# A change to a kernel

A Trainium2 kernel in raw Bass. Each change is traced through the code before it is run; then its result is given, and at the end why.

## The inputs

The reference program's inputs, by name, type and shape:

~~~text
L0_attn_x: float32 [4, 1024, 128]
L0_attn_Wq: float32 [1024, 128]
L0_attn_Wk: float32 [256, 128]
L0_attn_Wv: float32 [256, 128]
L0_attn_Wo: float32 [128, 1024]
L0_ffn_Wg: float32 [128, 8]
L0_ffn_W1: float32 [8, 128, 512]
L0_ffn_b1: float32 [8, 512]
L0_ffn_W2: float32 [8, 512, 128]
L0_ffn_b2: float32 [8, 128]
L0_c: float32 [4, 128]
L0_wmod: float32 [128, 768]
~~~

## The kernel

This version passes the check below. Parts that the changes do not touch are left out, as marked.

~~~python
from contextlib import ExitStack
import numpy as np
import concourse.bass as bass
from concourse import mybir
F32 = mybir.dt.float32
F32R = mybir.dt.float32r
BF16 = mybir.dt.bfloat16
I32 = mybir.dt.int32
U32 = mybir.dt.uint32
ALU = mybir.AluOpType
ACT = mybir.ActivationFunctionType
P = 128
BATCHES = 4
SEQ = 1024
HEADS, KV, D = 16, 4, 64
REP = HEADS // KV
SOFTCAP = 30.0
SCORE_SCALE = 1.0 / (D ** 0.5 * SOFTCAP)
EPS = 1e-5
EXPERTS, FF = 8, 512
FC = FF // P
TOKENS = BATCHES * SEQ
TILES = TOKENS // P
BATCH_TILES = SEQ // P
BLOCKS = TILES // 2
BT = 2 * P
CAP = TOKENS // EXPERTS
ST = CAP // P
HALF = P // 2
# ... lines 30 to 36 stand in the diff
def first(t):
# ... lines 38 to 45 stand in the diff
    ctx = ExitStack()
    with ctx:
        def sb(name, shape, dt=F32):
            return ctx.enter_context(nc.sbuf_tensor(name, shape, dt))
        def pb(name, shape):
            return ctx.enter_context(nc.psum_tensor(name, shape, F32))
        def sem(name):
            return ctx.enter_context(nc.semaphore(name))
# ... lines 54 to 62 stand in the diff
        PM = sb("PM", [P, PM_RING, 2 * REP * P])
        OU = sb("OU", [P, 4, REP * P])
        OH = sb("OH", [P, 2, 2, REP * P], F32R)
        OL = sb("OL", [P, 2, 2, REP * P], F32R)
        YT = sb("YT", [P, BT])
        SUMS = sb("SUMS", [P, REP * P])
# ... lines 69 to 74 stand in the diff
        WoH, WoL = sb("WoH", [P, 2 * REP, P], F32R), sb("WoL", [P, 2 * REP, P], F32R)
        Wg = sb("Wg", [P, EXPERTS])
        b1_col = sb("b1_col", [P, EXPERTS, FC])
# ... lines 78 to 84 left out
        at_first = RX[0:BATCHES, :, :].rearrange("b (j h) d -> b j (h d)", h=P // D)
# ... lines 86 to 88 left out
        XN = sb("XN", [P, BT])
        XF = sb("XF", [P, BT])
        XH, XL = sb("XH", [P, 2, BT], F32R), sb("XL", [P, 2, BT], F32R)
        stats1, mv1 = sb("stats1", [P, 2, 6]), sb("mv1", [P, TILES, 2])
        stats2, mv2 = sb("stats2", [P, 6]), sb("mv2", [P, TILES, 2])
        var1, rstd1 = sb("var1", [P, TILES]), sb("rstd1", [P, TILES])
        var2, rstd2 = sb("var2", [P, TILES]), sb("rstd2", [P, TILES])
        PAY = sb("PAY", [P, PAY_RING, ROW])
        h2T = sb("h2T", [P, P])
        logits, e8 = sb("logits", [P, TILES, 8]), sb("e8", [P, 8])
        top, top_at = sb("top", [P, TILES, 8]), sb("top_at", [P, TILES, 8], U32)
        neg_top, e_sum, gate = sb("neg_top", [P, TILES]), sb("e_sum", [P, TILES]), sb("gate", [P, TILES])
        onehot = sb("onehot", [P, TILES, EXPERTS], BF16)
        seen = sb("seen", [P, TILES + 1, EXPERTS], BF16)
        prod8 = sb("prod8", [P, EXPERTS])
        loc, slot, over = sb("loc", [P, TILES]), sb("slot", [P, TILES]), sb("over", [P, TILES])
        slot_i = sb("slot_i", [P, TILES], I32)
        zeros = sb("zeros", [P, P])
        ident = sb("ident", [P, P])
        before = sb("before", [P, P])
        earlier = YT[:, 0:P]
        earlier_b = sb("earlier_b", [P, P], BF16)
        ones_b = sb("ones_b", [P, P], BF16)
        ones32 = sb("ones32", [P, 32])
        neg_half = sb("neg_half", [P, 2])
        iota8i, iota8 = sb("iota8i", [P, EXPERTS], I32), sb("iota8", [P, EXPERTS])
# ... lines 115 to 129 stand in the diff
        own = pb("own", [P, 2, REP * P])
        turns = pb("turns", [P, 6, 512])
        x_in = [sem(f"x_in{b}") for b in range(BATCHES)]
        wk_in, wv_in, wq_in, c_in, wmod_in, wo_in, w1_in, b2_in, rest_in, mod_in = sems(
            "wk_in", "wv_in", "wq_in", "c_in", "wmod_in", "wo_in", "w1_in", "b2_in", "rest_in", "mod_in")
        mod_out, empty_in, row_rest_in = sems("mod_out", "empty_in", "row_rest_in")
        pay_out = [sem(f"pay_out{n}") for n in range(PAY_RING)]
        x1_out = [sem(f"x1_out{n}") for n in range(PAY_RING)]
        rows_in = [sem(f"rows_in{n}") for n in range(EXPERTS)]
        w2_in = [sem(f"w2_in{n}") for n in range(EXPERTS)]
        final_out = [sem(f"final_out{n}") for n in range(2)]
        consts, c_exped, c_plus, c_inverted, silu_done, columns_done, rows_done, mod_kept, sa_kept, ca_kept = sems(
            "consts", "c_exped", "c_plus", "c_inverted", "silu_done", "columns_done", "rows_done", "mod_kept", "sa_kept", "ca_kept")
        cb_kept, sign_done, size_done, gate_half, gates_kept, weights_h, weights_l = sems(
# ... lines 144 to 157 stand in the diff
            "wo_done", "yT_kept", "y_turned", "ga_done", "x1_done", "stats2_done", "mv2_done", "var2_done", "rstd2_done")
        n_done, m_done, h2_done, h2_turned, h2_kept, logits_done, l_kept, top_done, at_done, neg_done = sems(
            "n_done", "m_done", "h2_done", "h2_turned", "h2_kept", "logits_done", "l_kept", "top_done", "at_done", "neg_done")
        one_done, seen_done, e_done, gate_done, g_done, placed, loc_done, slot_done, over_done, slot_i_done, id_done = sems(
            "one_done", "seen_done", "e_done", "gate_done", "g_done", "placed", "loc_done", "slot_done", "over_done",
            "slot_i_done", "id_done")
        rows_turned, xTH_kept, xTL_kept, w1H_kept, w1L_kept, up_done, relu_done, down_done, b2_added, g_scaled, x_added = sems(
            "rows_turned", "xTH_kept", "xTL_kept", "w1H_kept", "w1L_kept", "up_done", "relu_done", "down_done", "b2_added",
            "g_scaled", "x_added")
        stage_q = w_stage[:, 0:HEADS * D]
        stage_k = w_stage[:, HEADS * D:(HEADS + KV) * D]
        stage_v = w_stage[:, (HEADS + KV) * D:(HEADS + 2 * KV) * D]
        stage_m = w_stage[:, (HEADS + 2 * KV) * D:(HEADS + 2 * KV) * D + 6 * P]
        stage_o = w_stage[:, EXPERTS * FF - HEADS * D:EXPERTS * FF].rearrange("p (i n) -> p i n", n=P)
        QH = HEADS * D // 2
        split = (
            (WkH[:, :], WkL[:, :], stage_k), (WqH[:, :QH], WqL[:, :QH], stage_q[:, :QH]), (WvH[:, :], WvL[:, :], stage_v),
            (WqH[:, QH:], WqL[:, QH:], stage_q[:, QH:]),
            (WoH[:, REP:, :], WoL[:, REP:, :], stage_o[:, REP:, :]), (WoH[:, :REP, :], WoL[:, :REP, :], stage_o[:, :REP, :]))
# ... lines 177 to 182 left out
        bank = {}
        def program_sp(sp):
            x_v = x.rearrange("(b t p) d -> b p t d", t=BATCH_TILES, p=P)
            sp.dma_start(x_sb[:, 0:BATCH_TILES, :], x_v[0]).then_inc(x_in[0], 16)
            sp.dma_start(cT[:, :], c).then_inc(c_in, 16)
            sp.dma_start(stage_m, wmod).then_inc(wmod_in, 16)
            sp.dma_start(stage_k, wk).then_inc(wk_in, 16)
            sp.dma_start(stage_v, wv).then_inc(wv_in, 16)
            sp.dma_start(stage_q, wq).then_inc(wq_in, 16)
            for b in range(1, BATCHES):
                sp.dma_start(x_sb[:, b * BATCH_TILES:(b + 1) * BATCH_TILES, :], x_v[b]).then_inc(x_in[b], 16)
            wo_v = wo.rearrange("(p h r d) n -> h d p r n", p=2, h=2, r=REP)
            for h in range(2):
                for p in range(2):
                    sp.dma_start(stage_o[h * HALF:(h + 1) * HALF, p * REP:(p + 1) * REP, :], wo_v[h, :, p]).then_inc(wo_in, 16)
            sp.dma_start(Wg[:, :], wg).then_inc(rest_in, 16)
            sp.dma_start(b1_col[:, :, :], b1).then_inc(rest_in, 16)
            sp.wait_ge(consts, CONSTS)
            sp.dma_start(sorted_rows.rearrange("(n p) r -> p n r", p=P),
                         empty_row.unsqueeze(1).to_broadcast([P, TILES, ROW])).then_inc(empty_in, 16)
            sp.wait_ge(cb_kept, 1)
            sp.wait_ge(gates_kept, 1)
            sp.dma_start(mod_dram, mod4_flat).then_inc(mod_out, 16)
            sp.wait_ge(mod_out, 16)
            sp.dma_start(mod[:, :, :, :].rearrange("p b j n -> p (b j n)"),
                         mod_dram.rearrange("b n -> (b n)").unsqueeze(0).to_broadcast([P, BATCHES * 4 * P])).then_inc(mod_in, 16)
            sp.wait_ge(weights_l, len(split))
            sp.wait_ge(columns_done, 1)
            sp.wait_ge(rows_done, 1)
            sp.dma_start(w1_sb, w1.rearrange("e h f -> h e f")).then_inc(w1_in, 16)
            for t in range(TILES):
                r = t % PAY_RING
                sp.wait_ge(x1_done, t + 1)
                sp.dma_start(out[t * P:(t + 1) * P, :], PAY[:, r, ROW_X:ROW_X + P]).then_inc(x1_out[r], 16)
            sp.wait_ge(pv_done, 2 * TILES)
# ... lines 218 to 224 stand in the diff
                if e == 0:
                    sp.dma_start(rows[e][:, :, 0:P], sorted_v[e][:, :, 0:P]).then_inc(rows_in[e], 16)
                    sp.dma_start(rows[e][:, :, P:ROW], sorted_v[e][:, :, P:ROW]).then_inc(row_rest_in, 16)
                    sp.wait_ge(oh_done, 2 * TILES)
                    sp.wait_ge(ol_done, 2 * TILES)
                else:
                    sp.dma_start(rows[e], sorted_v[e]).then_inc(rows_in[e], 16)
                sp.dma_start(w2_sb[e], w2[e].rearrange("(c p) n -> p c n", p=P)).then_inc(w2_in[e], 16)
            for n in range(2):
                sp.wait_ge(final_out[n], 16 * ST * EXPERTS // 2)
        def program_pe(pe):
            freed = [None] * 6
            place = [0]
            def take(*use):
                n = place[0]
                place[0] = (n + 1) % 6
                if freed[n] is not None:
# ... lines 242 to 247 stand in the diff
                return pe.matmul(dst, wl, xh, start=False, stop=True)
            def turn_x(k):
                n, ps = take("x", k)
                pe.wait_ge(normed1, 2 * k + 2)
                for j in range(2):
                    last = pe.transpose(ps[:, j * P:(j + 1) * P], XN[:, j * P:(j + 1) * P], ident[:, :])
                last.then_inc(x_turned, 1)
                freed[n] = xf_done, k + 1
            def project_k(k):
                n, ps = take("k", k)
                pe.wait_ge(xl_done, k + 1)
                for c_ in range(2):
# ... lines 260 to 266 stand in the diff
                    tok, dst = slice(j * P, (j + 1) * P), ps[:, j * BT:(j + 1) * BT]
                    pe.matmul(dst, XH[:, k % 2, tok], WvH[:, :], start=True, stop=False)
                    pe.matmul(dst, XL[:, k % 2, tok], WvH[:, :], start=False, stop=False)
                    last = pe.matmul(dst, XH[:, k % 2, tok], WvL[:, :], start=False, stop=True)
                last.then_inc(v_projected, 1)
                freed[n] = v_kept, k + 1
            def project_q(k, g):
                n, ps = take("q", k, g)
                for a in range(2):
# ... lines 276 to 307 stand in the diff
                pe.wait_ge(masked, u + 1)
                if t % 2 == 0 and h == 0:
                    pe.wait_ge(v_kept, t // 2 + 1)
                if not first(t):
                    pe.wait_ge(vd_done, later_tiles(t) + 1)
                parts = [(V, PM, u % PM_RING, t % V_RING)] if first(t) else [
                    (V, PR, u % P_RING, (t - 1) % V_RING), (VD, PM, u % PM_RING, t % VD_RING)]
                for m, (v, p, pr, vr) in enumerate(parts):
                    for a in range(2):
                        g = 2 * h + a
                        last = pe.matmul(ps[a * HALF:(a + 1) * HALF, :], v[:, vr, g * D:(g + 1) * D],
                                         p[:, pr, a * REP * P:(a + 1) * REP * P], start=(m == 0), stop=(m == len(parts) - 1))
                last.then_inc(pv_done, 1)
                freed[n] = o_kept, u + 1
            def sums(t):
                n, ps = take("sums", t)
                pe.wait_ge(masked if first(t) else exped, 2 * t + 2)
                for g in range(KV):
                    u = 2 * t + g // 2
                    p = PM[:, u % PM_RING, :] if first(t) else PR[:, u % P_RING, :]
                    last = pe.matmul(ps[32 * g:32 * g + 32, :], ones32[:, :], p[:, (g % 2) * REP * P:(g % 2 + 1) * REP * P],
                                     start=True, stop=True, tile_position=(0, 32 * g))
                last.then_inc(summed, 1)
                freed[n] = sums_kept, t + 1
            def turn_sums(t):
                n, ps = take("turned sums", t)
                pe.wait_ge(sums_kept, t + 1)
                for r in range(REP):
                    last = pe.transpose(ps[:, r * P:(r + 1) * P], SUMS[:, r * P:(r + 1) * P], ident[:, :])
                last.then_inc(sums_turned, 1)
                freed[n] = inverted, t + 1
            def turn_rs(t, h):
                n, ps = take("rs", t, h)
                pe.wait_ge(repeated, t + 1)
                for r in range(REP):
                    i = 2 * (h * REP + r)
                    last = pe.transpose(ps[:, r * P:(r + 1) * P], RX[:, i:i + 2, :].rearrange("q a d -> q (a d)"), ident[:, :])
                last.then_inc(rs_turned, 1)
                freed[n] = scaled, 2 * t + h + 1
            def out_project(k):
                n, ps = take("wo", k)
# ... lines 349 to 352 left out
                for i in range(2 * REP):
# ... lines 354 to 357 left out
                    last = pe.matmul(y, WoL[:, i, :], oh, start=False, stop=(i == 2 * REP - 1))
                last.then_inc(wo_done, 1)
                freed[n] = yT_kept, k + 1
            def turn_y(t):
                n, ps = take("y", t)
                pe.wait_ge(yT_kept, t // 2 + 1)
                pe.transpose(ps[:, 0:P], YT[:, t % 2 * P:(t % 2 + 1) * P], ident[:, :]).then_inc(y_turned, 1)
                freed[n] = ga_done, t + 1
            def turn_h2(t):
                n, ps = take("h2", t)
                pe.wait_ge(h2_done, t + 1)
                pe.transpose(ps[:, 0:P], PAY[:, t % PAY_RING, ROW_H:ROW_H + P], ident[:, :]).then_inc(h2_turned, 1)
                freed[n] = h2_kept, t + 1
            def score_experts(t):
                n, ps = take("logits", t)
                pe.wait_ge(h2_kept, t + 1)
                pe.matmul(ps[:, 0:EXPERTS], h2T[:, :], Wg[:, :], start=True, stop=True).then_inc(logits_done, 1)
                freed[n] = l_kept, t + 1
            def count(t):
                n, ps = take("count", t)
# ... lines 378 to 380 left out
                pe.matmul(ps[:, 0:EXPERTS], earlier_b[:, :], onehot[:, t, :], start=True, stop=False)
                pe.matmul(ps[:, 0:EXPERTS], ones_b[:, :], seen[:, t, :], start=False, stop=True).then_inc(placed, 1)
                freed[n] = loc_done, t + 1
            n, ps = take("columns")
            pe.wait_ge(silu_done, 1)
            pe.wait_ge(wmod_in, 16)
            for j in range(2):
                last = pe.matmul(ps[:, 4 * j:4 * j + BATCHES], stage_m[:, j * P:(j + 1) * P], siluT[:, :], start=True, stop=True)
            last.then_inc(columns_done, 1)
            freed[n] = ca_kept, 1
            n, ps = take("rows")
            pe.matmul(ps[0:BATCHES, :], siluT[:, :], stage_m[:, 2 * P:6 * P], start=True, stop=True).then_inc(rows_done, 1)
            freed[n] = mod_kept, 1
            pe.wait_ge(consts, CONSTS)
            for e in range(-2, TILES + 6, 2):
                if is_tile(e - 4):
# ... lines 397 to 404 stand in the diff
                    score_experts(e - 5)
                if is_tile(e - 2):
# ... lines 407 to 410 left out
                    project_q(e // 2, 0)
                    project_v(e // 2)
# ... lines 413 to 426 stand in the diff
                    project_q(e // 2, 2)
                if is_tile(e - 1):
                    attend(e - 1, 0)
                if is_tile(e + 2):
                    turn_x(e // 2 + 1)
# ... lines 432 to 442 stand in the diff
                    score_experts(e - 4)
                if is_tile(e - 1):
# ... lines 445 to 452 stand in the diff
                    if e == -2:
# ... lines 454 to 460 stand in the diff
                    project_q(e // 2 + 1, 1)
                if is_tile(e):
                    attend(e, 0)
# ... lines 464 to 470 stand in the diff
            def turn_rows(e):
                pe.wait_ge(rows_in[e], 16)
                if e >= 2:
                    pe.wait_ge(xTL_kept, e - 1)
                for s in range(ST):
                    last = pe.transpose(turn_banks[e % 2][:, s * P:(s + 1) * P], rows[e][:, s, ROW_H:ROW_H + P], ident[:, :])
                last.then_inc(rows_turned, 1)
            def up(e):
                pe.wait_ge(xTL_kept, e + 1)
                pe.wait_ge(w1L_kept, e + 1)
                for f in range(FC):
                    w = slice(f * P, (f + 1) * P)
                    if e:
                        pe.wait_ge(relu_done, FC * (e - 1) + f + 1)
                    three_passes(up_banks[f], w1H[:, e % 2, w], w1L[:, e % 2, w], xTH[:, e % 2, :],
                                 xTL[:, e % 2, :]).then_inc(up_done, 1)
            def down(e):
                pe.wait_ge(relu_done, FC * (e + 1))
                pe.wait_ge(w2_in[e], 16)
                for pair in range(2):
                    if e:
                        pe.wait_ge(b2_added, 2 * (e - 1) + pair + 1)
                    for s in (2 * pair, 2 * pair + 1):
                        for f in range(FC):
                            last = pe.matmul(down_banks[pair][:, s % 2 * P:(s % 2 + 1) * P], hidden[e % 2][:, f, s * P:(s + 1) * P],
                                             w2_sb[e][:, f, :], start=(f == 0), stop=(f == FC - 1))
                    last.then_inc(down_done, 1)
# ... lines 498 to 507 left out
        def program_act(act):
            def split_high(i):
                act.wait_ge(split_in[i], 64 if i in (SPLIT_O0, SPLIT_O1) else 16)
                act.activation(split[i][0], split[i][2], ACT.Copy).then_inc(weights_h, 1)
            def high_x(k):
# ... lines 513 to 516 left out
                if k >= 2:
                    act.wait_ge(v_projected, k - 1)
                    act.wait_ge(k_projected, k - 1)
                    for g in range(KV):
# ... lines 521 to 550 stand in the diff
                    act.wait_ge(masked, u - 3)
                pr = PR[:, u % P_RING, :]
                act.activation(pr, own[:, :, :].rearrange("p a n -> p (a n)"), ACT.Tanh, scale=SCORE_SCALE).then_inc(tanhed, 1)
            def expose(t, h):
                u = 2 * t + h
                pr = PR[:, u % P_RING, :]
                act.wait_ge(tanhed, u + 1)
                act.activation(pr, pr, ACT.Exp, scale=SOFTCAP).then_inc(exped, 1)
            def keep_o(t, h):
                u = 2 * t + h
                act.wait_ge(pv_done, u + 1)
# ... lines 562 to 564 left out
                act.activation(OU[:, u % 4, :], bank["pv", t, h], ACT.Copy).then_inc(o_kept, 1)
            def keep_sums(t):
# ... lines 567 to 569 left out
                act.activation(SUMS[:, :], bank["sums", t], ACT.Copy).then_inc(sums_kept, 1)
            def high_o(t, h):
# ... lines 572 to 575 left out
                act.activation(OH[:, t % 2, h, :], OU[:, u % 4, :], ACT.Copy).then_inc(oh_done, 1)
            def keep_y(k):
# ... lines 578 to 582 left out
                act.activation(YT[:, :], bank["wo", k][:, 0:BT], ACT.Copy).then_inc(yT_kept, 1)
            def keep_h2(t):
# ... lines 585 to 587 left out
                act.activation(h2T[:, :], bank["h2", t][:, 0:P], ACT.Copy).then_inc(h2_kept, 1)
# ... lines 589 to 600 left out
            act.wait_ge(rows_done, 1)
            act.activation(mod4_flat, bank["rows",][0:BATCHES, :], ACT.Copy).then_inc(mod_kept, 1)
# ... lines 603 to 616 stand in the diff
                    keep_o(e - 2, 0)
                    keep_sums(e - 2)
# ... lines 619 to 626 stand in the diff
                    keep_v(k)
                if is_tile(e - 1):
                    expose(e - 1, 0)
                if is_tile(e - 2):
# ... lines 631 to 647 stand in the diff
                    keep_h2(e - 4)
                if is_tile(e - 1):
# ... lines 650 to 654 left out
                    weigh(e, 0)
                    expose(e, 0)
# ... lines 657 to 664 stand in the diff
                    weigh(e, 1)
                    expose(e, 1)
# ... lines 667 to 669 left out
            def split_w1(e):
                if e >= 2:
                    act.wait_ge(up_done, FC * (e - 1))
                act.activation(w1H[:, e % 2, :], w1_sb[:, e, :], ACT.Copy).then_inc(w1H_kept, 1)
            def high_rows(e):
# ... lines 675 to 677 left out
                act.activation(xTH[:, e % 2, :], turn_banks[e % 2], ACT.Copy).then_inc(xTH_kept, 1)
# ... lines 679 to 686 left out
            act.wait_ge(masked, 2 * TILES)
# ... lines 688 to 697 left out
        def program_dve(dve):
            def split_low(i):
                dve.wait_ge(weights_h, i + 1)
                dve.tensor_tensor(split[i][1], split[i][2], split[i][0].bitcast(F32), ALU.subtract).then_inc(weights_l, 1)
            def measure1(t):
# ... lines 703 to 705 left out
                dve.bn_stats(stats1[:, t % 2, :], x_sb[:, t, :]).then_inc(stats1_done, 1)
# ... lines 707 to 709 left out
            def normalise1(t):
                k, j = divmod(t, 2)
# ... lines 712 to 714 left out
                dve.tensor_scalar(XN[:, j * P:(j + 1) * P], x_sb[:, t, :], mv1[:, t, 0:1], rstd1[:, t:t + 1],
                                  ALU.subtract, ALU.mult).then_inc(normed1, 1)
            def full_x(k):
# ... lines 718 to 721 left out
                dve.tensor_scalar(XF[:, :], bank["x", k][:, 0:BT], ca_col[:, b:b + 1], sa_col[:, b:b + 1],
                                  ALU.mult, ALU.add).then_inc(xf_done, 1)
# ... lines 724 to 751 stand in the diff
                    dve.wait_ge(repeated, t)
                dve.reciprocal(RS[:, :].rearrange("q (p r h) -> q r p h", p=2, r=REP),
                               bank["turned sums", t][:, 0:REP * P:32].rearrange("q (r p h) -> q r p h", r=REP, p=2)).then_inc(inverted, 1)
            def scale(t, h):
                o = OU[:, (2 * t + h) % 4, :]
                dve.wait_ge(rs_turned, 2 * t + h + 1)
                dve.wait_ge(o_kept, 2 * t + h + 1)
                dve.tensor_tensor(o, bank["rs", t, h], o, ALU.mult).then_inc(scaled, 1)
            def gate_y(t):
                r = t % PAY_RING
                dve.wait_ge(y_turned, t + 1)
                if t >= PAY_RING:
                    dve.wait_ge(pay_out[r], 16 * (t // PAY_RING))
                    dve.wait_ge(x1_out[r], 16 * (t // PAY_RING))
# ... lines 766 to 768 left out
                dve.tensor_tensor(PAY[:, r, ROW_X:ROW_X + P], bank["y", t][:, 0:P], mod[:, t // BATCH_TILES, 0, :],
                                  ALU.mult).then_inc(ga_done, 1)
            def add_x(t):
                xr = PAY[:, t % PAY_RING, ROW_X:ROW_X + P]
                dve.wait_ge(ga_done, t + 1)
                dve.tensor_tensor(xr, xr, x_sb[:, t, :], ALU.add).then_inc(x1_done, 1)
            def measure2(t):
# ... lines 776 to 778 left out
                dve.bn_stats(stats2[:, :], PAY[:, t % PAY_RING, ROW_X:ROW_X + P]).then_inc(stats2_done, 1)
# ... lines 780 to 782 left out
            def normalise2(t):
                pay = PAY[:, t % PAY_RING, :]
                dve.wait_ge(rstd2_done, t + 1)
                dve.tensor_scalar(pay[:, ROW_H:ROW_H + P], pay[:, ROW_X:ROW_X + P], mv2[:, t, 0:1], rstd2[:, t:t + 1],
                                  ALU.subtract, ALU.mult).then_inc(n_done, 1)
# ... lines 788 to 795 left out
            def keep_logits(t):
                dve.wait_ge(logits_done, t + 1)
                dve.tensor_copy(logits[:, t, :], bank["logits", t][:, 0:EXPERTS]).then_inc(l_kept, 1)
# ... lines 799 to 847 left out
            def keep_columns():
                dve.wait_ge(columns_done, 1)
                dve.tensor_copy(sa_col[:, :], bank["columns",][:, 0:BATCHES]).then_inc(sa_kept, 1)
                dve.tensor_scalar(ca_col[:, :], bank["columns",][:, 4:4 + BATCHES], 1.0, None, ALU.add).then_inc(ca_kept, 1)
            def prepare_mod():
                dve.wait_ge(mod_kept, 1)
                dve.tensor_scalar(mod4[:, 2, :], mod4[:, 2, :], 1.0, None, ALU.add).then_inc(cb_kept, 1)
                dve.tensor_scalar(sign4[:, :, :], gates4, 0.0, 0.5, ALU.is_ge, ALU.subtract).then_inc(sign_done, 1)
# ... lines 856 to 859 left out
                dve.wait_ge(gate_half, 1)
                dve.tensor_scalar(gates4, size4[:, :, :], 2.0, None, ALU.mult).then_inc(gates_kept, 1)
# ... lines 862 to 885 stand in the diff
                    gate_y(e - 4)
                if is_tile(e - 5):
# ... lines 888 to 891 left out
                    top8(e - 5)
                if is_tile(e - 4):
# ... lines 894 to 908 stand in the diff
                    scale(e - 2, 0)
                if is_tile(e - 5):
# ... lines 911 to 913 left out
                if is_tile(e - 2):
                    scale(e - 2, 1)
# ... lines 916 to 924 stand in the diff
                    locate(e - 5)
                if is_tile(e - 4):
                    shift2(e - 4)
                if is_tile(e - 5):
# ... lines 929 to 941 stand in the diff
                if is_tile(e + 2):
                    full_x(k + 1)
# ... lines 944 to 952 left out
                if is_tile(e) and not first(e):
                    merge(e, 0, 0)
                    merge(e, 0, 1)
# ... lines 956 to 1013 left out
            def low_w1(e):
                dve.wait_ge(w1H_kept, e + 1)
                dve.tensor_tensor(w1L[:, e % 2, :], w1_sb[:, e, :], w1H[:, e % 2, :].bitcast(F32), ALU.subtract).then_inc(w1L_kept, 1)
            def low_rows(e):
                dve.wait_ge(xTH_kept, e + 1)
                dve.tensor_tensor(xTL[:, e % 2, :], turn_banks[e % 2], xTH[:, e % 2, :].bitcast(F32), ALU.subtract).then_inc(xTL_kept, 1)
            def finish(e):
                for pair in range(2):
                    n = 2 * e + pair + 1
                    tiles = slice(2 * pair, 2 * pair + 2)
                    dst, rw = done_rows[e % 2][:, tiles, :], rows[e][:, tiles, :]
# ... lines 1025 to 1028 left out
                    if e >= 2:
                        dve.wait_ge(final_out[e % 2], 16 * ST * (e // 2))
                    dve.tensor_tensor(dst, down_banks[pair][:, 0:2 * P].rearrange("p (s d) -> p s d", s=2),
                                      b2_row[:, e, :].unsqueeze(1).to_broadcast([P, 2, P]), ALU.add).then_inc(b2_added, 1)
                    dve.wait_ge(b2_added, n)
                    dve.tensor_tensor(dst, dst, rw[:, :, ROW_G:ROW_G + P], ALU.mult).then_inc(g_scaled, 1)
# ... lines 1035 to 1046 left out
        def program_pool(pool):
# ... lines 1048 to 1081 left out
            def mask(t, h):
                u = 2 * t + h
                pool.wait_ge(exped, u + 1)
                if u >= PM_RING:
                    pool.wait_ge(pv_done, u - PM_RING + 1)
                    if first((u - PM_RING) // 2):
                        pool.wait_ge(summed, (u - PM_RING) // 2 + 1)
                pool.affine_select(out=PM[:, u % PM_RING, :].rearrange("p (r n) -> p r n", n=P),
                                   in_=PR[:, u % P_RING, :].rearrange("p (r n) -> p r n", n=P), compare_op=ALU.is_ge, fill=0.0,
                                   base=0, pattern=[[0, 2 * REP], [1, P]], channel_multiplier=-1).then_inc(masked, 1)
# ... lines 1092 to 1099 left out
            def low_o(t, h):
                pool.wait_ge(oh_done, 2 * t + h + 1)
                pool.tensor_tensor(OL[:, t % 2, h, :], OU[:, (2 * t + h) % 4, :], OH[:, t % 2, h, :].bitcast(F32),
                                   ALU.subtract).then_inc(ol_done, 1)
# ... lines 1104 to 1108 left out
            def name_row(t):
                r = t % PAY_RING
                if t >= PAY_RING:
                    pool.wait_ge(pay_out[r], 16 * (t // PAY_RING))
# ... lines 1113 to 1160 left out
            for r in range(PAY_RING):
                pool.wait_ge(x1_out[r], 16 * (TILES // PAY_RING))
# ... lines 1163 to 1175 left out
def kernel(L0_attn_x, L0_attn_Wq, L0_attn_Wk, L0_attn_Wv, L0_attn_Wo, L0_ffn_Wg, L0_ffn_W1, L0_ffn_b1,
           L0_ffn_W2, L0_ffn_b2, L0_c, L0_wmod):
    import concourse.bacc as bacc
    from concourse.bass_utils import run_bass_kernel_spmd
# ... lines 1180 to 1186 stand in the diff
        "wg": ascon(L0_ffn_Wg),
        "w1": ascon(L0_ffn_W1),
        "b1": ascon(np.transpose(np.reshape(L0_ffn_b1, (EXPERTS, FC, P)), (2, 0, 1))),
        "w2": ascon(L0_ffn_W2),
        "b2": ascon(L0_ffn_b2),
        "c": ascon(np.transpose(L0_c)),
        "wmod": ascon(L0_wmod),
# ... lines 1194 to 1199 left out
    return r.results[0]["out_dram"].reshape(BATCHES, SEQ, P)
~~~

## The check

Each version is built for the chip and then run in the instruction-level simulator with its race detector on. The run must end, and the outputs must be finite and agree with the reference within bounds. A version can fail by a data race, a semaphore race, a deadlock, NaN or inf, wrong values, a read of memory that it has not written, or a refusal by the build. The simulator fills memory that was never written with NaN and refuses most reads of bytes that still belong to an earlier tile. The race detector takes semaphore waits and drains, with what follows from them, as order. Queue order serves between TensorE's matmuls and transposes, except in the row-tile case below; on another engine it does not order a compute instruction's write after an earlier compute instruction's read, whatever the distance. It also counts as data races, when nothing orders them, two engines on one PSUM bank and 32-partition quadrant, reads included; two matmuls from different row tiles of one tiling mode into one bank and quadrant; and two Pool instructions in which different Q7 cores both read or both write the same 16 partitions, the cores being counted from each operand's start partition. A wait on an engine's compute instruction covers its earlier compute instructions. Most reads of SBUF or PSUM bytes last written under another tensor's name are refused, padding included.

## Change 1, to the kernel above

~~~diff
--- before.py
+++ after.py
@@ -30,7 +30,7 @@
 HALVES = (slice(0, HALF), slice(HALF, P))
 ROW_H, ROW_G, ROW_X, ROW_ID, ROW = 0, P, 2 * P, 3 * P, 400
 NO_TOKEN = 1 << 20
-K_RING, T_RING, V_RING, VD_RING, P_RING, PM_RING, PAY_RING = 3, 2, 6, 4, 4, 3, 4
+K_RING, Q_RING, V_RING, VD_RING, P_RING, PM_RING, PAY_RING = 3, 2, 6, 4, 4, 3, 4
 LAST = TILES - 1
 def is_tile(t):
     return 0 <= t < TILES
@@ -38,8 +38,8 @@
     return t % BATCH_TILES == 0
 def later_tiles(t):
     return t - (t + BATCH_TILES - 1) // BATCH_TILES
-def pairs(t, h, a):
-    return 4 * later_tiles(t) + 2 * h + a + 1
+def merges(t, h, half):
+    return 4 * later_tiles(t) + 2 * h + half + 1
 def build(nc, x, wq, wk, wv, wo, wg, w1, b1, w2, b2, c, wmod, out):
     sorted_rows = nc.dram_tensor("sorted_rows", [TOKENS, ROW], F32, kind="Internal").ap()
     mod_dram = nc.dram_tensor("mod_dram", [BATCHES, 4 * P], F32, kind="Internal").ap()
@@ -54,9 +54,8 @@
         def sems(*names):
             return [sem(n) for n in names]
         x_sb = sb("x_sb", [P, TILES, P])
-        T = sb("T", [P, T_RING, HEADS, BT], F32R)
-        KH = sb("KH", [P, K_RING, KV, BT], F32R)
-        KL = sb("KL", [P, K_RING, KV, BT], F32R)
+        Q = sb("Q", [P, Q_RING, 2 * REP, BT])
+        K = sb("K", [P, K_RING, 2, BT])
         V = sb("V", [P, V_RING, KV * D])
         VD = sb("VD", [P, VD_RING, KV * D])
         PR = sb("PR", [P, P_RING, 2 * REP * P])
@@ -69,6 +68,8 @@
         RS = sb("RS", [P, HEADS])
         RX = sb("RX", [P, HEADS, D])
         w_stage = sb("w_stage", [P, EXPERTS * FF])
+        rows_at = sb("rows_at", [P, 4 * ST * ROW])
+        xT = sb("xT", [P, 2, 2, CAP], F32R)
         WqH, WqL = sb("WqH", [P, HEADS * D], F32R), sb("WqL", [P, HEADS * D], F32R)
         WkH, WkL = sb("WkH", [P, KV * D], F32R), sb("WkL", [P, KV * D], F32R)
         WvH, WvL = sb("WvH", [P, KV * D], F32R), sb("WvL", [P, KV * D], F32R)
@@ -115,15 +116,15 @@
         tok_id = sb("tok_id", [P, TILES], I32)
         empty_row = PAY[:, PAY_RING - 1, :]
         rows = []
-        for wide in (x_sb[:, :, :].rearrange("p a b -> p (a b)"), T[:, :, :, :].rearrange("p a b c -> p (a b c)").bitcast(F32),
-                     KH[:, :, :, :].rearrange("p a b c -> p (a b c)").bitcast(F32)):
+        for wide in (rows_at[:, :], x_sb[:, :, :].rearrange("p a b -> p (a b)"),
+                     Q[:, :, :, :].rearrange("p a b c -> p (a b c)")):
             for i in range(wide.shape[1] // (ST * ROW)):
                 rows.append(wide[:, i * ST * ROW:(i + 1) * ST * ROW].rearrange("p (s r) -> p s r", r=ROW))
         W2 = [part.rearrange("p a (c n) -> p (a c) n", n=P) for part in (PM[:, 1:3, :], OU[:, :, :])]
         w2_sb = [W2[e // (EXPERTS // 2)][:, e % (EXPERTS // 2) * FC:(e % (EXPERTS // 2) + 1) * FC, :] for e in range(EXPERTS)]
         w1_sb = w_stage[:, :].rearrange("p (e f) -> p e f", e=EXPERTS)
         hidden = [PR[:, 2 * n:2 * n + 2, :].rearrange("p a (b s) -> p (a b) s", s=CAP) for n in range(2)]
-        xTH, xTL = (KL[:, n, :, :].rearrange("p (a b) c -> p a (b c)", a=2) for n in range(2))
+        xTH, xTL = xT[:, 0, :, :], xT[:, 1, :, :]
         w1H, w1L = (w[:, :].rearrange("p (n f) -> p n f", n=2) for w in (WqH, WqL))
         b2_row = V[:, 0:4, :].rearrange("p a (b n) -> p (a b) n", n=P)
         done_rows = [PM[:, 0, n * ST * P:(n + 1) * ST * P].rearrange("p (s d) -> p s d", s=ST) for n in range(2)]
@@ -144,14 +145,11 @@
             "cb_kept", "sign_done", "size_done", "gate_half", "gates_kept", "weights_h", "weights_l")
         stats1_done, mv1_done, var1_done, rstd1_done, normed1, x_turned, xh_done, xf_done, xl_done = sems(
             "stats1_done", "mv1_done", "var1_done", "rstd1_done", "normed1", "x_turned", "xh_done", "xf_done", "xl_done")
-        k_projected, v_projected, v_kept, vd_done = sems("k_projected", "v_projected", "v_kept", "vd_done")
+        k_projected, k_kept, v_projected, v_kept, vd_done = sems("k_projected", "k_kept", "v_projected", "v_kept", "vd_done")
         q_projected = [sem(f"q_projected{g}") for g in range(KV)]
-        q_high = [sem(f"q_high{g}") for g in range(KV)]
-        q_low = [sem(f"q_low{g}") for g in range(KV)]
-        k_high, k_twice, k_low, k_low_twice = ([sem(f"{n}{m}") for m in range(2)] for n in (
-            "k_high", "k_twice", "k_low", "k_low_twice"))
-        own_scored, before_scored, merged, tanhed, exped, masked, pv_done, o_kept = sems(
-            "own_scored", "before_scored", "merged", "tanhed", "exped", "masked", "pv_done", "o_kept")
+        q_kept = [sem(f"q_kept{n}") for n in range(KV)]
+        scored, merged, tanhed, exped, masked, pv_done, o_kept = sems(
+            "scored", "merged", "tanhed", "exped", "masked", "pv_done", "o_kept")
         summed, sums_kept, sums_turned, inverted, repeated, rs_turned, scaled, oh_done, ol_done = sems(
             "summed", "sums_kept", "sums_turned", "inverted", "repeated", "rs_turned", "scaled", "oh_done", "ol_done")
         wo_done, yT_kept, y_turned, ga_done, x1_done, stats2_done, mv2_done, var2_done, rstd2_done = sems(
@@ -218,7 +216,7 @@
             sp.dma_start(b2_row, b2.unsqueeze(0).to_broadcast([P, EXPERTS, P])).then_inc(b2_in, 16)
             sorted_v = sorted_rows.rearrange("(e s p) r -> e p s r", s=ST, p=P)
             sp.wait_ge(empty_in, 16)
-            sp.wait_ge(own_scored, 4 * TILES)
+            sp.wait_ge(scored, 2 * TILES)
             for r in range(PAY_RING):
                 sp.wait_ge(pay_out[r], 16 * (TILES // PAY_RING))
             for e in range(EXPERTS):
@@ -242,6 +240,14 @@
                     pe.wait_ge(freed[n][0], freed[n][1])
                 bank[use] = turns[:, n, :]
                 return n, bank[use]
+            def take_two(*use):
+                n = place[0] % 5
+                place[0] = (n + 2) % 6
+                for one in (n, n + 1):
+                    if freed[one] is not None:
+                        pe.wait_ge(freed[one][0], freed[one][1])
+                bank[use] = turns[:, n:n + 2, :]
+                return n, bank[use]
             def three_passes(dst, wh, wl, xh, xl):
                 pe.matmul(dst, wh, xh, start=True, stop=False)
                 pe.matmul(dst, wh, xl, start=False, stop=False)
@@ -260,7 +266,7 @@
                     w = slice(c_ * P, (c_ + 1) * P)
                     last = three_passes(ps[:, c_ * BT:(c_ + 1) * BT], WkH[:, w], WkL[:, w], XH[:, k % 2, :], XL[:, k % 2, :])
                 last.then_inc(k_projected, 1)
-                freed[n] = k_low[0], k + 1
+                freed[n] = k_kept, k + 1
             def project_v(k):
                 n, ps = take("v", k)
                 for j in range(2):
@@ -276,32 +282,42 @@
                     w = slice((2 * g + a) * P, (2 * g + a + 1) * P)
                     last = three_passes(ps[:, a * BT:(a + 1) * BT], WqH[:, w], WqL[:, w], XH[:, k % 2, :], XL[:, k % 2, :])
                 last.then_inc(q_projected[g], 1)
-                freed[n] = q_low[g], 2 * k + 2
-            def score(dst, t, key_tile, g):
-                q = T[:, t // 2 % T_RING, 4 * g:4 * g + 4, (t % 2) * P:(t % 2 + 1) * P]
-                at = slice(key_tile % 2 * P, (key_tile % 2 + 1) * P)
-                ring = key_tile // 2 % K_RING
-                pe.matmul(dst, KH[:, ring, g, at], q, start=True, stop=False)
-                return pe.matmul(dst, KL[:, ring, g, at], q, start=False, stop=True)
-            def score_own(t, h):
-                if t % 2 == 0 and h == 0:
-                    for m in range(2):
-                        pe.wait_ge(k_low_twice[m], t // 2 + 1)
+                freed[n] = q_kept[g], k + 1
+            def score(t, h):
+                k, j = divmod(t, 2)
+                if j == 0:
+                    pe.wait_ge(k_kept, k + 1)
+                    pe.wait_ge(q_kept[2 * h], k + 1)
+                    pe.wait_ge(q_kept[2 * h + 1], k + 1)
                 if 2 * t + h:
                     pe.wait_ge(tanhed, 2 * t + h)
-                for a in range(2):
-                    g = 2 * h + a
-                    if t % 2 == 0:
-                        pe.wait_ge(q_low[g], 2 * (t // 2) + 2)
-                    score(own[:, a, :], t, t, g).then_inc(own_scored, 1)
-            def score_before(t, h):
-                for a in range(2):
-                    n, ps = take("before", t, h, a)
-                    g = 2 * h + a
-                    if t % 2 == 0:
-                        pe.wait_ge(q_low[g], 2 * (t // 2) + 2)
-                    score(ps, t, t - 1, g).then_inc(before_scored, 1)
-                    freed[n] = merged, pairs(t, h, a)
+                def q(a, lo, hi):
+                    return Q[HALVES[a], k % Q_RING, h * REP:(h + 1) * REP, j * P + lo:j * P + hi]
+                def keys(a, tile, half):
+                    at = tile % 2 * P + half * HALF
+                    return K[HALVES[a], tile // 2 % K_RING, h, at:at + HALF]
+                def scores(half, a, lo, hi):
+                    return own[HALVES[half], a, :].rearrange("p (r n) -> p r n", n=P)[:, :, lo:hi]
+                if first(t):
+                    for half in range(2):
+                        for a in range(2):
+                            last = pe.matmul(scores(half, a, 0, P), keys(a, t, half), q(a, 0, P), start=True, stop=True)
+                    last.then_inc(scored, 1)
+                    return
+                n, ps = take_two("before", t, h)
+                def part(half, a):
+                    return ps[HALVES[half], a, :].rearrange("p (r n) -> p r n", n=P)[:, :, HALVES[half]]
+                pe.matmul(scores(0, 0, 0, P), keys(0, t, 0), q(0, 0, P), start=True, stop=True)
+                pe.matmul(scores(1, 0, HALF, P), keys(0, t, 1), q(0, HALF, P), start=True, stop=True)
+                pe.matmul(part(0, 1), keys(1, t - 1, 0), q(1, 0, HALF), start=True, stop=True)
+                pe.matmul(part(1, 1), keys(1, t - 1, 1), q(1, HALF, P), start=True, stop=True)
+                pe.matmul(scores(1, 0, 0, HALF), keys(0, t - 1, 1), q(0, 0, HALF), start=True, stop=True)
+                pe.matmul(scores(0, 1, 0, P), keys(1, t, 0), q(1, 0, P), start=True, stop=True)
+                pe.matmul(scores(1, 1, HALF, P), keys(1, t, 1), q(1, HALF, P), start=True, stop=True)
+                pe.matmul(part(0, 0), keys(0, t - 1, 0), q(0, 0, HALF), start=True, stop=True)
+                pe.matmul(part(1, 0), keys(0, t - 1, 1), q(0, HALF, P), start=True, stop=True)
+                pe.matmul(scores(1, 1, 0, HALF), keys(1, t - 1, 1), q(1, 0, HALF), start=True, stop=True).then_inc(scored, 1)
+                freed[n] = freed[n + 1] = merged, merges(t, h, 1)
             def attend(t, h):
                 n, ps = take("pv", t, h)
                 u = 2 * t + h
@@ -397,8 +413,6 @@
                     out_project((e - 4) // 2)
                 if is_tile(e - 2):
                     sums(e - 2)
-                if is_tile(e - 1):
-                    score_before(e - 1, 0)
                 if is_tile(e - 4):
                     turn_y(e - 4)
                 if is_tile(e - 5):
@@ -413,14 +427,12 @@
                 if is_tile(e - 2):
                     attend(e - 2, 1)
                     turn_rs(e - 2, 0)
-                if is_tile(e - 1):
-                    score_before(e - 1, 1)
                 if is_tile(e - 2):
                     turn_rs(e - 2, 1)
                 if is_tile(e):
                     project_q(e // 2, 3)
                 if is_tile(e - 1):
-                    score_own(e - 1, 1)
+                    score(e - 1, 1)
                 if is_tile(e - 5):
                     count(e - 5)
                 if is_tile(e):
@@ -432,11 +444,9 @@
                 if is_tile(e - 4):
                     turn_h2(e - 4)
                 if is_tile(e):
-                    score_own(e, 0)
+                    score(e, 0)
                 if is_tile(e - 1):
                     sums(e - 1)
-                if is_tile(e) and not first(e):
-                    score_before(e, 0)
                 if is_tile(e - 3):
                     turn_y(e - 3)
                 if is_tile(e - 4):
@@ -445,8 +455,6 @@
                     turn_sums(e - 1)
                     attend(e - 1, 1)
                     turn_rs(e - 1, 0)
-                if is_tile(e) and not first(e):
-                    score_before(e, 1)
                 if is_tile(e - 1):
                     turn_rs(e - 1, 1)
                 if is_tile(e + 2):
@@ -454,7 +462,7 @@
                         pe.wait_ge(weights_l, SPLIT_Q0 + 1)
                     project_k(e // 2 + 1)
                 if is_tile(e):
-                    score_own(e, 1)
+                    score(e, 1)
                 if is_tile(e - 4):
                     count(e - 4)
                 if is_tile(e + 2):
@@ -464,7 +472,7 @@
                 if is_tile(e - 3):
                     turn_h2(e - 3)
                 if is_tile(e):
-                    score_own(e + 1, 0)
+                    score(e + 1, 0)
             for n in range(6):
                 pe.wait_ge(freed[n][0], freed[n][1])
             pe.wait_ge(tanhed, 2 * TILES)
@@ -521,30 +529,29 @@
                         act.wait_ge(q_projected[g], k - 1)
                 act.activation(XH[:, k % 2, :], bank["x", k][:, 0:BT], ACT.Identity, bias=sa_col[:, b:b + 1],
                                scale=ca_col[:, b:b + 1]).then_inc(xh_done, 1)
-            def keep_k(k, m, half, done):
+            def keep_k(k):
                 act.wait_ge(k_projected, k + 1)
-                if k >= 3:
-                    act.wait_ge(own_scored, 4 * (2 * k - 4) + 4)
-                act.activation(KH[half, k % K_RING, m::2, :], bank["k", k][HALVES[m], :].rearrange("p (c n) -> p c n", c=2),
-                               ACT.Copy).then_inc(done, 1)
+                if k >= K_RING:
+                    act.wait_ge(scored, 2 * (2 * (k - K_RING) + 2) + 2)
+                act.activation(K[:, k % K_RING, :, :], bank["k", k].rearrange("p (c n) -> p c n", c=2), ACT.Copy).then_inc(k_kept, 1)
             def keep_v(k):
                 act.wait_ge(v_projected, k + 1)
                 if k >= 3:
                     act.wait_ge(pv_done, 2 * (2 * k - 4) + 2)
                 r = 2 * k % V_RING
                 act.activation(V[:, r:r + 2, :], bank["v", k].rearrange("p (t n) -> p t n", t=2), ACT.Copy).then_inc(v_kept, 1)
-            def keep_q(k, g, odd):
-                act.wait_ge(q_projected[g], k + 1)
-                if k >= 2:
-                    act.wait_ge(own_scored, 4 * (2 * k - 3) + 4)
-                act.activation(T[HALVES[odd], k % T_RING, 4 * g + odd:4 * g + 4:2, :],
-                               bank["q", k, g][HALVES[odd], :].rearrange("p (c n) -> p c n", c=2), ACT.Copy).then_inc(q_high[g], 1)
+            def keep_q(k, n):
+                act.wait_ge(q_projected[n], k + 1)
+                if k >= Q_RING:
+                    act.wait_ge(scored, 2 * (2 * (k - Q_RING) + 1) + 2)
+                act.activation(Q[:, k % Q_RING, 2 * n:2 * n + 2, :], bank["q", k, n].rearrange("p (c n) -> p c n", c=2),
+                               ACT.Copy).then_inc(q_kept[n], 1)
             def weigh(t, h):
                 u = 2 * t + h
                 if first(t):
-                    act.wait_ge(own_scored, 4 * t + 2 * h + 2)
+                    act.wait_ge(scored, 2 * t + h + 1)
                 else:
-                    act.wait_ge(merged, pairs(t, h, 1))
+                    act.wait_ge(merged, merges(t, h, 1))
                 if t >= 2:
                     act.wait_ge(pv_done, u - 3)
                     act.wait_ge(summed, t - 1)
@@ -603,14 +610,11 @@
             for e in range(-2, TILES + 6, 2):
                 k = e // 2
                 if is_tile(e):
-                    keep_k(k, 1, HALVES[1], k_high[1])
-                    keep_k(k, 0, HALVES[0], k_high[0])
-                    keep_k(k, 0, HALVES[1], k_twice[0])
+                    keep_k(k)
                 if is_tile(e - 5):
                     keep_h2(e - 5)
                 if is_tile(e):
-                    keep_q(k, 1, 0)
-                    keep_q(k, 1, 1)
+                    keep_q(k, 1)
                 if is_tile(e - 4):
                     keep_y(k - 2)
                 if is_tile(e - 2):
@@ -619,8 +623,7 @@
                 if is_tile(e - 6):
                     exp_gate(e - 6)
                 if is_tile(e):
-                    keep_q(k, 0, 0)
-                    keep_q(k, 0, 1)
+                    keep_q(k, 0)
                 if is_tile(e - 1):
                     weigh(e - 1, 0)
                 if is_tile(e):
@@ -631,17 +634,14 @@
                     keep_o(e - 2, 1)
                     high_o(e - 2, 0)
                 if is_tile(e):
-                    keep_q(k, 3, 0)
+                    keep_q(k, 3)
                 if is_tile(e - 2):
                     high_o(e - 2, 1)
                 if is_tile(e):
-                    keep_q(k, 3, 1)
-                    keep_q(k, 2, 0)
+                    keep_q(k, 2)
                 if is_tile(e - 1):
                     weigh(e - 1, 1)
                     expose(e - 1, 1)
-                if is_tile(e):
-                    keep_q(k, 2, 1)
                 if is_tile(e + 2):
                     high_x(k + 1)
                 if is_tile(e - 4):
@@ -657,8 +657,6 @@
                 if is_tile(e - 1):
                     keep_o(e - 1, 1)
                     high_o(e - 1, 0)
-                if is_tile(e + 2):
-                    keep_k(k + 1, 1, HALVES[0], k_twice[1])
                 if is_tile(e - 1):
                     high_o(e - 1, 1)
                 if is_tile(e):
@@ -724,28 +722,12 @@
             def low_x(k):
                 dve.wait_ge(xf_done, k + 1)
                 dve.tensor_tensor(XL[:, k % 2, :], XF[:, :], XH[:, k % 2, :].bitcast(F32), ALU.subtract).then_inc(xl_done, 1)
-            def low_k(k, m):
-                mine = HALVES[m]
-                for done in (k_high[m], k_twice[m]):
-                    dve.wait_ge(done, k + 1)
-                dve.tensor_tensor(KL[mine, k % K_RING, m::2, :], bank["k", k][mine, :].rearrange("p (c n) -> p c n", c=2),
-                                  KH[mine, k % K_RING, m::2, :].bitcast(F32), ALU.subtract).then_inc(k_low[m], 1)
-            def low_k_twice(k, m):
-                dve.wait_ge(k_low[m], k + 1)
-                dve.tensor_copy(KL[HALVES[1 - m], k % K_RING, m::2, :],
-                                KL[HALVES[m], k % K_RING, m::2, :].bitcast(F32)).then_inc(k_low_twice[m], 1)
-            def low_q(k, g, odd):
-                mine, other = HALVES[odd], HALVES[1 - odd]
-                dve.wait_ge(q_high[g], 2 * k + odd + 1)
-                dve.tensor_tensor(T[other, k % T_RING, 4 * g + odd:4 * g + 4:2, :],
-                                  bank["q", k, g][mine, :].rearrange("p (c n) -> p c n", c=2),
-                                  T[mine, k % T_RING, 4 * g + odd:4 * g + 4:2, :].bitcast(F32), ALU.subtract).then_inc(q_low[g], 1)
-            def merge(t, h, a):
-                dve.wait_ge(own_scored, 4 * t + 2 * h + a + 1)
-                dve.wait_ge(before_scored, pairs(t, h, a))
-                dve.copy_predicated(own[:, a, :].rearrange("p (r n) -> p r n", n=P),
-                                    before[:, :].bitcast(U32).unsqueeze(1).to_broadcast([P, REP, P]),
-                                    bank["before", t, h, a].rearrange("p (r n) -> p r n", n=P)).then_inc(merged, 1)
+            def merge(t, h, half):
+                mine = HALVES[half]
+                dve.wait_ge(scored, 2 * t + h + 1)
+                dve.copy_predicated(own[mine, :, :].rearrange("p a (r n) -> p (a r) n", n=P)[:, :, mine],
+                                    before[mine, mine].bitcast(U32).unsqueeze(1).to_broadcast([HALF, 2 * REP, HALF]),
+                                    bank["before", t, h][mine, :, :].rearrange("p a (r n) -> p (a r) n", n=P)[:, :, mine]).then_inc(merged, 1)
             def invert(t):
                 dve.wait_ge(sums_turned, t + 1)
                 if t:
@@ -862,24 +844,15 @@
             prepare_silu()
             for e in range(-6, TILES + 8, 2):
                 k = e // 2
-                if is_tile(e):
-                    low_k(k, 1)
-                    low_k(k, 0)
                 if is_tile(e - 6):
                     find_over(e - 6)
-                if is_tile(e):
-                    low_q(k, 1, 0)
                 if is_tile(e - 6):
                     negate(e - 6)
-                if is_tile(e):
-                    low_q(k, 1, 1)
-                if is_tile(e - 1):
-                    if not first(e - 1):
-                        merge(e - 1, 0, 0)
+                if is_tile(e - 1):
+                    merge(e - 1, 0, 0)
+                    merge(e - 1, 0, 1)
                 if is_tile(e - 2):
                     invert(e - 2)
-                if is_tile(e - 1):
-                    merge(e - 1, 0, 1)
                 if is_tile(e - 6):
                     invert_gate(e - 6)
                 if is_tile(e - 4):
@@ -894,15 +867,10 @@
                     measure2(e - 4)
                 if is_tile(e - 6):
                     add_seen(e - 6)
-                if is_tile(e):
-                    low_q(k, 0, 0)
-                    low_q(k, 0, 1)
                 if is_tile(e - 4):
                     gather2(e - 4)
                 if is_tile(e - 5):
                     which(e - 5)
-                if is_tile(e):
-                    low_k_twice(k, 0)
                 if is_tile(e - 6):
                     gate_row(e - 6)
                 if is_tile(e - 2):
@@ -916,9 +884,6 @@
                 if is_tile(e - 1):
                     merge(e - 1, 1, 0)
                     merge(e - 1, 1, 1)
-                if is_tile(e):
-                    low_k_twice(k, 1)
-                    low_q(k, 3, 0)
                 if is_tile(e - 4):
                     modulate2(e - 4)
                 if is_tile(e - 5):
@@ -929,13 +894,8 @@
                     find_slot(e - 5)
                 if is_tile(e - 6):
                     number_slot(e - 6)
-                if is_tile(e):
-                    low_q(k, 3, 1)
-                    low_q(k, 2, 0)
                 if is_tile(e - 5):
                     find_over(e - 5)
-                if is_tile(e):
-                    low_q(k, 2, 1)
                 if e == -2:
                     keep_columns()
                     split_low(SPLIT_K)
@@ -1180,7 +1140,7 @@
     ascon = np.ascontiguousarray
     arrays = {
         "x": ascon(L0_attn_x).reshape(TOKENS, P),
-        "wq": ascon(np.transpose(L0_attn_Wq)),
+        "wq": ascon(np.transpose(np.reshape(L0_attn_Wq, (2, 2, REP, D, P)), (4, 0, 2, 1, 3))).reshape(P, HEADS * D),
         "wk": ascon(np.transpose(L0_attn_Wk)),
         "wv": ascon(np.transpose(L0_attn_Wv)),
         "wo": ascon(np.transpose(L0_attn_Wo)),
~~~

### Trace

1. Hunks in order.
- Constants: `T_RING` becomes `Q_RING` = 2, and `pairs` becomes `merges`.
- SBUF: T, KH and KL go. Q, K, `rows_at` and `xT` come; `rows` and `xTH/xTL` are re-pointed.
- Semaphores: `k_kept`, `q_kept[n]` and `scored` replace the high/low, twice and own/before sets.
- SP waits `scored` 2*TILES.
- PE gains `take_two`. `score` writes `own` and two banks of `turns`; the `score_before` calls go; `freed` for k and q changes.
- ACT: one `keep_k`, one `keep_q` per n; `weigh` waits change.
- DVE: `low_k`, `low_k_twice` and `low_q` go; `merge` works per half over both banks.
- Host: wq columns are permuted.

2. Space. T was 2*16*256*4 = 32768 B and KH+KL were 24576 B, 57344 B in all. New: Q 2*8*256*4 = 16384, K 3*2*256*4 = 6144, `rows_at` 6400*4 = 25600, xT 2*2*512*4 = 8192, in all 56320 B. The total shrinks by 1024 B. Fewer semaphores are used than before.

3. Do eight `rows` exist? ST*ROW = 1600. `rows_at` 6400 gives 4, x_sb 4096 gives 2, Q 4096 gives 2: exactly 8. DMA into Q (e = 6, 7) must follow every read of Q. `sp.wait_ge(scored, 2 * TILES)` is 64, and `scored` rises once per (t,h) on both paths, 64 in all. x_sb is now e = 4, 5, behind the same `pay_out` waits. `rows_at` and `xT` have no earlier user, and each view stays inside one tensor name.

4. Head layout. Host reshape (h, a, r, d, P), transposed to (P, h, r, a, d): column ((4h+r)*2+a)*64+d. `project_q(k, n)` takes 128-wide chunks 2n+c = 4h+r, whose partition half is a. `keep_q` stores them at `Q[:, k % Q_RING, 2 * n:2 * n + 2, :]`, and `q(a,..)` reads `h * REP:(h + 1) * REP` in HALVES[a]: group 2h+a, head r. K chunk c has group 2c in the low half and 2c+1 in the high one; `keys` reads chunk h, half a: group 2h+a. Both operands sit in the same 64 partitions. `own` bank a then holds group 2h+a in r order, which `attend` and `sums` expect.

5. Is `own` completely and rightly filled for a non-first t? Key half 0 gets all queries from tile t. Key half 1 gets queries 64..127 from t and 0..63 from t-1. That last block has key > query throughout, so t-1 is right. Key half 0 with queries 64..127 has key < query throughout, so t is right. The diagonal blocks need the merge: `part(half, a)` writes rows HALVES[half], columns HALVES[half], from keys half of t-1, and `merge` reads exactly `[mine, ...][:, :, mine]` under `before[mine, mine]`. Nothing unwritten is read, and the tanh over both banks finds all 1024 columns written.

6. Start flags. Every matmul has start=True, and two of them share own bank 0, quadrants 2 and 3. The PSUM page says start clears bits, not data. No group accumulates across instructions here, so earlier columns survive.

7. Row tiles. Keys at partitions 0..63 are one row tile and 64..127 another. Could two meet in one bank and quadrant? `scores(half, a,..)` always goes to own bank a from row tile a; `part(half, a)` to ps bank a from row tile a. For t = 0 the loop has the same property. Between successive (t,h), `pe.wait_ge(tanhed, 2 * t + h)` intervenes. A turns bank that changes from n+1 to n is separated by the `merged` wait in `freed`. No pair is left.

8. Merge operands: out [64, 8, 64] in PSUM, mask [64, 8, 64] by broadcast in SBUF, data [64, 8, 64] in PSUM. That is one PSUM input and one SBUF input, 4-byte elements, starts at 0 or 64. (a r) merges with step 128 because the two banks are adjacent. Legal by the printed rules.

9. Counts. `merges(1,0,0)` = 1, `merges(1,1,1)` = 4, `merges(2,0,1)` = 4*1+2 = 6; t = 7 gives base 24 and t = 9 base 28, with first tile 8 adding nothing. DVE calls (e-1) with e even, never first; (e,0) is guarded; the (e,1) calls are not printed. `weigh` waits the second half's count, which covers the first.

10. Ring reuse. `keep_k(3)` waits `scored` 2*(2)+2 = 6: tiles 0, 1, 2, the last reader of K[0] being tile 2 as t-1. `keep_q(2)` waits 2*1+2 = 4: tiles 0 and 1. At k = 15: K waits 54 and Q waits 56, both long issued. `score` at j = 0 waits k_kept and both q_kept; j = 1 and later reads of tile t-1 follow them on PE.

11. `take_two`: place 0..4 gives n = place; place 5 gives n = 0, then 2. Place 4 gives banks 4, 5 and then 0. It never leaves range. A skipped bank 5 keeps its old `freed` entry, which is still its last use.

12. Can the rotation deadlock? Middle trip, tail of PE: k(k+1), before(e,1) two, count, q(k+1,1), pv(e,0), h2(e-3), before(e+1,0) two, then wo, sums. The bank of k(k+1) is taken again by h2(e-3), or by pv(e,0) after a skip. Its reader `keep_k(k+1)` is first in the next ACT trip, behind `expose(e, 1)`, which needs only score(e,1), already issued. The bank of q(k+1,1) goes to sums or wo; `keep_q(k+1,1)` has `keep_k(k+1)` and `keep_h2(e-3)` ahead of it in its trip.

13. In the first half, before(e-1,1) may land on v or pv(e-2,1), whose ACT readers need only `merge(e-1,0,·)`; this now stands near the head of DVE's trip. For sums(e-1) after a skip the bank may be pv(e-1,0)'s; `keep_o` must precede `keep_sums`. The first half prints that order; lines 650 to 654 are not shown. With 12, no cycle appears in printed lines.

14. Removed waits. DVE no longer sees q_high. XF rewritten by `full_x(k+1)`: `turn_x(k+1)` on PE follows projections that waited `xl_done`, so x_turned carries that order if `full_x` waits it (lines 718 to 721 not shown; it reads that bank). XL is covered alike. `merge` writing `own` after the previous tanh's read: PE waited `tanhed` before the matmul behind `scored`. Other DVE scratch waits are not printed.

15. Banks k and q now have ACT as their sole reader, so `freed` on `k_kept` and `q_kept` covers all.

16. Weighing. Nothing certain was found. The riskiest access is `merge` in two banks of `own` and of `turns`, closed by `dve.wait_ge(scored, 2 * t + h + 1)` and, on reuse, `freed[n] = freed[n + 1] = merged, merges(t, h, 1)`. What remains is a hidden ordering that the removed DVE waits supplied, or a bank cycle through unseen lines. The forecast is a pass.

Verdict before the run: it passes the check (chance of passing: 77 in 100).

### Result

The version passed the check. It also gave the right result on a Trainium2 chip.

## Why change 1 passed

A near version failed with a data race:

~~~text
PsumBankConflict: PSUM bank conflict (core 0): PE WRITE(turns) and the earlier PE WRITE(turns) both use PSUM bank 3, partitions 0-31, and nothing orders them: the earlier instruction is PE instruction #68 and engine PE is only synchronized with PE instructions through #57. PSUM collision: two Tensor Engine matmuls from different row tiles (stationary operands at SBUF partitions 64 and 0, tiling mode 64x64) write the same PSUM bank quadrant (partitions 0-63 and 0-63) without ordering. The PE array runs different row tiles of one tiling mode concurrently; on trn2 this is NRT error 1004 (PSUM_COLLISION) at 4 or more fp32 columns per matmul and silently wrong sums at 1-2 columns.
[cut]
~~~

From that version to this one (the hunks that bear on the fault; one other is left out):

~~~diff
--- before.py
+++ after.py
@@ -241,4 +241,12 @@
                 bank[use] = turns[:, n, :]
                 return n, bank[use]
+            def take_two(*use):
+                n = place[0] % 5
+                place[0] = (n + 2) % 6
+                for one in (n, n + 1):
+                    if freed[one] is not None:
+                        pe.wait_ge(freed[one][0], freed[one][1])
+                bank[use] = turns[:, n:n + 2, :]
+                return n, bank[use]
             def three_passes(dst, wh, wl, xh, xl):
                 pe.matmul(dst, wh, xh, start=True, stop=False)
@@ -297,7 +305,7 @@
                     last.then_inc(scored, 1)
                     return
-                n, ps = take("before", t, h)
+                n, ps = take_two("before", t, h)
                 def part(half, a):
-                    return ps[HALVES[half], a * REP * HALF:(a + 1) * REP * HALF].rearrange("p (r n) -> p r n", n=HALF)
+                    return ps[HALVES[half], a, :].rearrange("p (r n) -> p r n", n=P)[:, :, HALVES[half]]
                 pe.matmul(scores(0, 0, 0, P), keys(0, t, 0), q(0, 0, P), start=True, stop=True)
                 pe.matmul(scores(1, 0, HALF, P), keys(0, t, 1), q(0, HALF, P), start=True, stop=True)
@@ -310,5 +318,5 @@
                 pe.matmul(part(1, 0), keys(0, t - 1, 1), q(0, HALF, P), start=True, stop=True)
                 pe.matmul(scores(1, 1, 0, HALF), keys(1, t - 1, 1), q(1, 0, HALF), start=True, stop=True).then_inc(scored, 1)
-                freed[n] = merged, merges(t, h, 1)
+                freed[n] = freed[n + 1] = merged, merges(t, h, 1)
             def attend(t, h):
                 n, ps = take("pv", t, h)
@@ -720,5 +728,5 @@
                 dve.copy_predicated(own[mine, :, :].rearrange("p a (r n) -> p (a r) n", n=P)[:, :, mine],
                                     before[mine, mine].bitcast(U32).unsqueeze(1).to_broadcast([HALF, 2 * REP, HALF]),
-                                    bank["before", t, h][mine, :].rearrange("p (r n) -> p r n", n=HALF)).then_inc(merged, 1)
+                                    bank["before", t, h][mine, :, :].rearrange("p a (r n) -> p (a r) n", n=P)[:, :, mine]).then_inc(merged, 1)
             def invert(t):
                 dve.wait_ge(sums_turned, t + 1)
~~~

The place most likely to break is the ten-matmul block in `score`. `q(a, ...)` and `keys(a, ...)` start at partition 0 for a = 0 and 64 for a = 1, so `a` selects the row tile. Two row tiles may not write one PSUM bank and quadrant unordered. The PSUM skill page states this for row tiles of one tiling mode, and the message agrees.

The near version took a single bank with `take("before", t, h)` and separated the two groups only by column: `a * REP * HALF:(a + 1) * REP * HALF`. Its message names two writes to `turns` in PSUM bank 3, stationary operands at 64 and 0, and outputs at partitions 0-63 in both. The likely pair is `part(0, 1)` and `part(0, 0)`. No wait stands between them, and queue order does not serve across row tiles.

Here `ps[HALVES[half], a, :]` over `turns[:, n:n + 2, :]` gives each row tile its own bank, and `own[HALVES[half], a, :]` does the same for the other scores. Reuse is ordered by the loop over `freed[one]` for both banks, by `freed[n] = freed[n + 1] = merged, merges(t, h, 1)`, and for `own` by the `tanhed` wait. `n = place[0] % 5` keeps the pair within six banks. The run and the chip result agree with this.

The trace in hindsight. Step 7 decided it: row tile `a` always writes bank `a`. Step 16 ranked `merge` as the riskiest access instead, though its wait on `scored` is plain.
Step 12 is false in "which needs only score(e,1)": `expose(e, 1)` waits `tanhed` from `weigh(e, 1)`, which for a non-first tile waits `merged`, and from t = 2 also `pv_done` at u - 3, `summed` at t - 1 and `masked` at u - 3. Step 13 repeats this with "need only `merge(e-1,0,·)`". The `pv_done` and `summed` waits name work issued earlier on PE. `merged` names DVE work, which waits `scored` and stands behind other DVE waits that are partly left out, so the printed lines alone do not rule out a cycle.
Steps 9, 13 and 14 leaned on left-out lines; the pass settles the doubts about a bank cycle and the removed DVE waits for this build.

To carry over. When matmuls whose operands start at partitions 0 and 64 are packed into PSUM without waits between them, check that each row tile has its own bank wherever their output quadrants meet; separate columns do not help.
